# A change to a kernel

A Trainium2 kernel in raw Bass. Each change is traced through the code before it is run; then its result is given, and at the end why.

## The inputs

From the reference program:

~~~python
kernel_name = 'mk_adj_preln_d4_adj_r2_f03cf6'
~~~

The reference program's inputs, by name, type and shape:

~~~text
x: float32 [4096, 128]
adj: float32 [4096, 4096]
L0_gnn_W: float32 [128, 128]
L0_gnn_b: float32 [128]
L1_gnn_W: float32 [128, 128]
L1_gnn_b: float32 [128]
L2_gnn_weight: float32 [128, 128]
L2_gnn_a_l: float32 [128]
L2_gnn_a_r: float32 [128]
L2_gnn_b: float32 [128]
L3_gnn_gat_W: float32 [3, 128, 128]
L3_gnn_gat_a: float32 [3, 256, 1]
L3_gnn_edge_Wih: float32 [384, 128]
L3_gnn_edge_Whh: float32 [384, 128]
L3_gnn_edge_bih: float32 [384]
L3_gnn_edge_bhh: float32 [384]
L3_gnn_node_Wih: float32 [384, 128]
L3_gnn_node_Whh: float32 [384, 128]
L3_gnn_node_bih: float32 [384]
L3_gnn_node_bhh: float32 [384]
~~~

## The kernel

This version passes the check below. Parts that the changes do not touch are left out, as marked.

~~~python
import itertools
from contextlib import ExitStack
import concourse.bass as bass
from concourse import mybir
from concourse.alu_op_type import AluOpType as ALU
ACT = mybir.ActivationFunctionType
AX = mybir.AxisListType
F32 = mybir.dt.float32
F32R = mybir.dt.float32r
BF16 = mybir.dt.bfloat16
I32 = mybir.dt.int32
FP8 = mybir.dt.float8e4
P = 128
N = 4096
T = N // P
W = 512
C = N // W
Q = W // P
G = T // Q
UNIT = Q * W
HEADS = 3
# ... lines 22 to 26 left out
WINDOWS = P // (3 * HEADS)
STEP = 120.0
LIFT = 78.0
VCOLS = 3 * HEADS * WINDOWS
ECOLS = 3 * 2 * HEADS + 1
EPAD = 32
WHOLE = 1
SCORES = 2 * HEADS
RING_EDGE = 6
RING_OUT = 4
MASKS = 4
MLOADS = 8
HIGHS = 3
# ... lines 40 to 42 left out
GBUFS = 3
WINDOW_MIN = 2.3e-19
ROUND = 12582912.0
LN_STEPS = {"deg": 5, "agg0": 6, "agg1": 6, "gat": 11}
LN_ROOT = {"deg": 3, "agg0": 4, "agg1": 4, "gat": 9}
GAT_TAKEN = 5
# ... lines 49 to 55 stand in the diff
    if isinstance(c, int):
        return slice(step * c + off, step * c + off + size)
    return bass.ds(c * step + off, size)
class Steps:
    def __init__(self, eng, sem, k, c):
        self.eng, self.sem, self.k, self.base, self.n = eng, sem, k, c * k, 0
    def inc(self, instruction):
        self.n += 1
        instruction.then_inc(self.sem, 1)
    def link(self, instruction):
        self.inc(instruction)
        self.eng.wait_ge(self.sem, self.base + self.n)
    def done(self):
        assert self.n == self.k, (self.sem, self.n)
# ... lines 70 to 73 left out
def build(nc, x_d, rows_d, cols_d, diag_d, w_d, gru_d, col_d, row_d, masks_d, lines_d, out_d):
    with ExitStack() as ctx:
# ... lines 76 to 84 left out
        ring = sb("ring", [P, G * UNIT])
# ... lines 86 to 129 left out
        e6 = sb("e6", [P, T * SCORES])
# ... lines 131 to 135 left out
        wconst = sb("wconst", [P, 2 * WINDOWS])
        inv32 = sb("inv32", [P, 1])
        shift = sb("shift", [P, HEADS * WINDOWS])
# ... lines 139 to 156 left out
        SP = 7680
# ... lines 158 to 165 left out
        made = [plus_minus(work, b) for b in range(MASKS - 1)] + [plus_minus(temps, 3)]
        sums_sb = hn[:, :]
        signs = [b[:, 0:UNIT // 4] for b in (hT, outT)]
        SPLIT = (Q - WHOLE) * W
        def edge_hi(n):
            first = (MASKS - 1) * UNIT // 2 + (n % HIGHS) * SPLIT
            return a_hi[:, first:first + SPLIT]
        kept = [plus_minus(ring[:, RING_OUT * UNIT:G * UNIT], b) for b in range(MLOADS)]
        VB = Q * HEADS * WINDOWS
        dsum, dok, dwin = (hn[:, i * VB:(i + 1) * VB] for i in range(3))
# ... lines 176 to 181 stand in the diff
            b = n % GROUPS
            size = HEADS * W
            if b < 5:
                return work[:, b * size:(b + 1) * size]
            if b < 7:
                return reg3[:, (b - 5) * size:(b - 4) * size]
# ... lines 188 to 209 left out
        s_ln, s_root, s_hturn, s_hT, s_proj, s_pkeep = (
            {p: sem(f"{p}_{what}") for p in NODE}
# ... lines 212 to 217 left out
        PASSES = ("agg0", "agg1", "gat", "edge", "norm", "out")
        s_mm = {p: sem(f"{p}_unit_multiplied") for p in PASSES}
        s_sum, s_turn = ({p: sem(f"{p}_{what}") for p in ("agg0", "agg1", "edge", "norm")}
# ... lines 221 to 223 left out
        s_gmm = s_mm["gat"]
        s_hkept = sem("gat_h_kept")
        s_fix = {p: sem(f"{p}_diagonal_cleared") for p in ("edge", "out")}
# ... lines 227 to 229 left out
        s_stored = [sem(f"masks_stored{b}") for b in range(MASKS)]
        s_mload = [sem(f"masks_loaded{b}") for b in range(MLOADS)]
        s_ee, s_prep, s_ptop, s_vexp = sem("edge_steps"), sem("prep_steps"), sem("prep_top"), sem("prep_exp")
# ... lines 233 to 240 left out
        s_src, s_gm, s_ga, s_gv, s_ct, s_res = ({p: sem(f"{p}_{what}") for p in ("edge", "out")}
# ... lines 242 to 244 left out
        def hold(eng):
            eng.sem_inc(s_passed, 1)
        SLOTS = {"agg0": G, "agg1": G, "gat": G, "edge": RING_EDGE, "out": RING_OUT}
        arrival, landed = {}, [0] * G
        for p in SLOTS:
# ... lines 250 to 255 stand in the diff
        def ring_at(p, g, off=0, size=UNIT, c=0):
            slot = (c * G + g) % SLOTS[p]
            return slice(slot * UNIT + off, slot * UNIT + off + size)
        def unit_read(p, n):
            return (s_y, (n + 1) * Q) if p == "out" else (s_mm[p], n + 1)
# ... lines 261 to 265 left out
        def _(sp):
            sp.dma_start(x[:, :].rearrange("p (t f) -> p t f", f=P),
                         x_d.rearrange("(t p) f -> p t f", p=P)).then_inc(s_xin, 16)
            for dst, src in ((wts, w_d), (cols, col_d), (rows, row_d), (gru, gru_d), (diag, diag_d)):
                sp.dma_start(dst[:, :], src).then_inc(s_const, 16)
            for s in range(4):
                sp.dma_start(ring[:, s * N:(s + 1) * N], rows_d[s * P:(s + 1) * P, :]).then_inc(s_rows[s], 16)
            with sp.Fori(1, C) as c:
                for s in range(4):
                    sp.wait_ge(s_degd, c * 4 + (s - 3))
                    sp.wait_ge(s_dega, c * 4 + (s - 3))
                    sp.dma_start(ring[:, s * N:(s + 1) * N], rows_d[at(c, W, s * P, P), :]).then_inc(s_rows[s], 16)
            user = {}
            def load(p, n):
                slot = n % SLOTS[p]
                if slot in user:
                    sp.wait_ge(*unit_read(*user[slot]))
                else:
                    sp.wait_ge(s_degd, T - 3 + slot // 2)
                    sp.wait_ge(s_dega, T - 3 + slot // 2)
                user[slot] = (p, n)
                sp.dma_start(ring[:, slot * UNIT:(slot + 1) * UNIT],
                             cols_d[n * P:(n + 1) * P, :]).then_inc(s_unit[slot], 16)
            def store_masks(n):
# ... lines 290 to 302 stand in the diff
                    load(p, n)
            for n in range(RING_EDGE):
                load("edge", n)
            for n in range(C * G):
                store_masks(n)
                if n + RING_EDGE < C * G:
# ... lines 309 to 315 stand in the diff
            def spread(first_row, c, dst):
                return sp.dma_start(dst.rearrange("p (k i) -> p k i", k=HEADS),
                                    lines_d[first_row:first_row + HEADS, c * W:(c + 1) * W].unsqueeze(0)
                                    .to_broadcast([P, HEADS, W]))
            def load_guards(c):
                sp.wait_ge(s_line, 16 * (c + 1))
                if c > 1:
                    sp.wait_ge(s_clamp, (c - 1) * T)
                    sp.wait_ge(s_relu, (c - 1) * T)
                spread(0, c, guards_at(c)).then_inc(s_guards[c % 2], 16)
            def load_dens(c):
                if c:
                    sp.wait_ge(s_nk, HEADS * c)
# ... lines 329 to 335 stand in the diff
            for n in range(RING_OUT, C * G):
                load("out", n)
                if n % G == 6:
                    c = n // G
                    load_dens(c)
                    if c and c + 1 < C:
                        load_guards(c + 1)
        @block.gpsimd
        def _(pool):
# ... lines 345 to 350 left out
        def _(act):
# ... lines 352 to 354 left out
            def keep_hT(p, c, first, func):
                act.wait_ge(s_hturn[p], c + 1)
                if not first:
                    act.wait_ge(s_proj[p], c)
                elif p != "deg":
                    act.wait_ge(s_proj[NODE[NODE.index(p) - 1]], C)
                act.activation(hT[:, :], bank[3][:, :], func).then_inc(s_hT[p], 1)
            def deg_body(c, first):
                for s in range(4):
                    act.wait_ge(s_rows[s], c * 16 + 16)
                    if s or not first:
                        act.wait_ge(s_dega, c * 4 + s)
                    act.activation(work[:, 0:N // 2], ring[:, s * N + N // 2:(s + 1) * N], ACT.Copy,
# ... lines 368 to 370 left out
                    if s == 2:
                        keep_hT("deg", c, first, ACT.Relu)
# ... lines 373 to 375 left out
            def project_keep(p, c):
# ... lines 377 to 380 left out
                else:
                    act.activation(xw[:, at(c, Q, 0, Q), 0:P], bank[4][:, :].rearrange("p (q f) -> p q f", q=Q), ACT.Copy)
                    act.activation(reg4[:, at(c, W, 0, W)], bank[5][:, :], ACT.Copy,
                                   scale=1 - SLOPE).then_inc(s_pkeep_act, 1)
            def exponentials(first, end):
                act.wait_ge(s_pkeep["agg1"], end // Q)
                v = elr[:, 2 * first:2 * end].rearrange("p (t h) -> p h t", h=2)
                tiles_ = slice(first, end)
                act.activation(el02[:, tiles_], v[:, 0, :], ACT.Exp, scale=SLOPE).then_inc(s_e02, 1)
                act.activation(er02[:, tiles_], v[:, 1, :], ACT.Copy, scale=SLOPE).then_inc(s_e02, 1)
                act.activation(er08[:, tiles_], v[:, 1, :], ACT.Copy, scale=1 - SLOPE).then_inc(s_e02, 1)
            for p in ("agg0", "agg1"):
# ... lines 393 to 397 left out
                def keep_sum(p, c):
                    act.wait_ge(s_mm[p], c * G)
                    if c > 1:
                        act.wait_ge(s_turn[p], c - 1)
                    elif p == "agg1":
                        act.wait_ge(s_bnturn, C)
                    act.activation(outT[:, :], bank[(c - 1) % 2][:, :], ACT.Copy).then_inc(s_sum[p], 1)
                for c in range(C):
                    for g in range(G):
# ... lines 407 to 417 left out
                        if g >= 4 or c:
                            act.wait_ge(s_mm[p], c * G + (g - 3))
                        elif p == "agg1":
                            act.wait_ge(s_mm["agg0"], G * C - 3 + g)
                        elif g == 0:
                            act.wait_ge(s_dega, T)
                        act.activation(a_hi[:, (g % 4) * UNIT:(g % 4 + 1) * UNIT],
                                       ring[:, ring_at(p, g)], ACT.Copy).then_inc(s_ahi[p], 1)
# ... lines 426 to 435 left out
            def store_hT(c):
                act.wait_ge(s_hturn["gat"], c)
                act.activation(reg2[:, at(c, W, -W, W)], bank[3][:, :], ACT.Copy).then_inc(s_hT["gat"], 1)
# ... lines 439 to 441 left out
            for c in range(C):
                for g in range(G):
# ... lines 444 to 464 left out
                    else:
                        act.wait_ge(s_mm["agg1"], G * C - 3 + n)
# ... lines 467 to 471 left out
                    act.activation(gunit(n)[:, 0:2 * W], gunit(n)[:, 0:2 * W], ACT.Exp).then_inc(s_gexp, 1)
                    act.wait_ge(s_grelu, 2 * (n + 1))
                    for q in (2, 3):
                        m, y = g * Q + q, gunit(n)[:, q * W:(q + 1) * W]
                        act.activation(y, y, ACT.Exp, bias=er02[:, m:m + 1]).then_inc(s_gexp, 1)
# ... lines 477 to 488 left out
            def high_parts(n):
                c, g = n // G, n % G
                if n == 0:
                    act.wait_ge(s_mm["gat"], G * C)
                    act.wait_ge(s_gy, G * C)
                if c == 0:
                    act.wait_ge(s_hkept, g + 1)
                    act.activation(h_hi[:, g * W:(g + 1) * W], reg1[:, g * W:(g + 1) * W],
                                   ACT.Copy).then_inc(s_hhi, 1)
                if n >= HIGHS:
                    act.wait_ge(s_mm["edge"], n - HIGHS + 1)
                act.activation(edge_hi(n), ring[:, ring_at("edge", g, WHOLE * W, SPLIT, c=c)],
                               ACT.Copy).then_inc(s_ehi, 1)
# ... lines 502 to 509 left out
            def keep_edge(c):
                act.wait_ge(s_mm["edge"], c * G)
# ... lines 512 to 515 left out
                act.activation(sums_sb, bank[(c - 1) % 2][:, :], ACT.Copy).then_inc(s_sum["edge"], 1)
                if c > 1:
                    act.wait_ge(s_gm["edge"], c - 1)
                act.activation(e_temps[0], bank[2 + (c - 1) % 2][:, :], ACT.Copy).then_inc(s_src["edge"], 1)
            def gates(p, c):
                gr, gz = (e_temps if p == "edge" else n_temps)[1:3]
                b = 4 * PARTS.index(p)
                act.wait_ge(s_gm[p], c)
                if c > 1:
                    act.wait_ge(s_gv[p], (c - 1) * CELL_STEPS)
                act.activation(gr, bank[5][:, :], ACT.Tanh, bias=gb[:, b:b + 1], scale=0.5)
                act.activation(gz, bank[6][:, :], ACT.Tanh, bias=gb[:, b + 1:b + 2], scale=0.5).then_inc(s_ga[p], 1)
# ... lines 528 to 531 left out
            for c in range(C):
                for g in range(G):
# ... lines 534 to 539 left out
                        candidate("edge", c - 1)
                    if c and g == 1:
                        keep_edge(c)
                    if c and g == 7:
                        gates("edge", c)
                    if n + 2 < C * G:
# ... lines 546 to 557 stand in the diff
                if c > 1:
                    act.wait_ge(s_turn["norm"], c - 1)
                act.activation(outT[0:VCOLS, :], bank[(c - 1) % 2][0:VCOLS, :], ACT.Copy).then_inc(s_sum["norm"], 1)
            def guards(c):
                act.wait_ge(s_ne, (c - 1) * NORM_STEPS + NORM_EXP)
                act.activation(gd[:, 5 * Q * HEADS:6 * Q * HEADS], gd[:, 4 * Q * HEADS:5 * Q * HEADS],
                               ACT.Exp).then_inc(s_nexp, 1)
            def guard_rows(c):
# ... lines 566 to 568 left out
                act.activation(linebuf[:, :], bank[3 if c < C else 0][0:SCORES, :], ACT.Copy).then_inc(s_nrow, 1)
# ... lines 570 to 576 left out
            def keep_edge_support(c):
# ... lines 578 to 580 left out
                act.activation(n_temps[0], bank[0][:, :], ACT.Copy, scale=1.0 / HEADS).then_inc(s_src["out"], 1)
# ... lines 582 to 585 left out
            def first_clamps(n):
# ... lines 587 to 591 left out
                elif n >= 5:
                    act.wait_ge(s_mm["norm"], G * C)
# ... lines 594 to 598 left out
            for c in range(C):
                for t in range(T):
# ... lines 601 to 607 left out
                    if c and t == 17:
                        gates("out", c)
# ... lines 610 to 617 left out
                    act.activation(tiles(n), tiles(n), ACT.Exp, scale=-1.0).then_inc(s_exp, 1)
            keep_edge_support(C)
            gates("out", C)
# ... lines 621 to 624 left out
        def _(dve):
            def spread(ap, n, axis=2):
                shape = [P, ap.shape[1]]
                shape.insert(axis, n)
                return ap.unsqueeze(axis).to_broadcast(shape)
            s = Steps(dve, s_dc, 2, 0)
            dve.memset(inv32[:, :], 1.0 / 32)
            for b in range(WINDOWS):
                dve.memset(wconst[:, b:b + 1], STEP * b + LIFT)
                dve.memset(wconst[:, WINDOWS + b:WINDOWS + b + 1], float(WINDOWS - b))
            dve.wait_ge(s_pc, 3)
            dve.tensor_scalar(offdiag[:, :], ident[:, :], -1.0, 1.0, ALU.mult, ALU.add)
            dve.tensor_copy(ident_r[:, :], ident[:, :])
            s.inc(dve.tensor_reduce(select[:, :], ident[:, :].rearrange("p (q m) -> p m q", q=Q)[:, 0:ECOLS, :],
                                    AX.X, ALU.add))
            dve.wait_ge(s_const, 16 * 5)
            for cell in range(2):
                bi, bh = 9 + 6 * cell, 12 + 6 * cell
                dve.tensor_tensor(gb[:, 4 * cell:4 * cell + 2], cols[:, bi:bi + 2], cols[:, bh:bh + 2], ALU.add)
# ... lines 644 to 648 left out
            s = Steps(dve, s_dw, 2, 0)
            s.inc(dve.tensor_scalar(gb_v, gb_v, 0.5, None, ALU.mult))
            dve.wait_ge(s_pw, 1)
            dve.tensor_copy(wlr[:, :], bank[7][:, 0:2])
            dve.tensor_copy(wel[:, :], bank[7][:, 0:1].to_broadcast([P, P]))
            dve.tensor_copy(wa[:, :].rearrange("p (h k) -> p h k", h=2),
                            bank[7][:, 2:2 + SCORES].rearrange("p (k h) -> p h k", h=2))
            s.inc(dve.tensor_copy(b2all[:, :], bank[6][:, 0:P]))
# ... lines 657 to 659 left out
            def norm_in(s, c):
# ... lines 661 to 667 left out
                s.inc(dve.tensor_scalar(rstd[:, 0:Q], mv[:, 1:2 * Q:2], EPS, None, ALU.add))
            def norm_out(s, p, c, cc):
                dve.wait_ge(s_root[p], cc)
                s.link(dve.reciprocal(rstd[:, 2 * Q:3 * Q], rstd[:, Q:2 * Q]))
                for q in range(Q):
                    last = dve.tensor_scalar(hn[:, q * P:(q + 1) * P], x[:, at(c, W, q * P, P)],
                                             mv[:, 2 * q:2 * q + 1], rstd[:, 2 * Q + q:2 * Q + q + 1],
                                             ALU.subtract, ALU.mult)
                return last
            dve.wait_ge(s_xin, 16)
            def deg_body(c, first):
                s = Steps(dve, s_ln["deg"], LN_STEPS["deg"], c)
                for t in range(4):
# ... lines 681 to 688 left out
                    dve.tensor_reduce(degp[:, at(c, 2 * Q, 2 * t, 1)], ring[:, t * N:t * N + N // 2],
                                      AX.X, ALU.add).then_inc(s_degd, 1)
# ... lines 691 to 719 left out
            def bn_norm(g):
                if g:
                    dve.wait_ge(s_bnturn, g)
                dve.tensor_scalar(outT[:, :], reg3[:, g * W:(g + 1) * W], bnmv[:, 0:1], bnmv[:, 5:6],
                                  ALU.subtract, ALU.mult).then_inc(s_bnnorm, 1)
# ... lines 725 to 740 left out
            for p in ("agg0", "agg1"):
# ... lines 742 to 751 left out
                for c in range(C):
# ... lines 753 to 755 left out
                    for g in range(G):
# ... lines 757 to 770 left out
                        dve.tensor_tensor(a_lo[:, ring_at(p, g)], ring[:, ring_at(p, g)],
                                          a_hi[:, (g % 4) * UNIT:(g % 4 + 1) * UNIT].bitcast(F32),
                                          ALU.subtract).then_inc(s_alo[p], 1)
# ... lines 774 to 782 left out
            def clear_tables():
                dve.wait_ge(s_mm["agg1"], G * C)
# ... lines 785 to 787 left out
            def gat_nodes_in(c, s):
                e = el02[:, at(c, Q, -Q, Q)]
                dve.wait_ge(s_mm["gat"], c * G)
# ... lines 791 to 833 left out
            def gat_max(n):
# ... lines 835 to 840 left out
                else:
                    dve.wait_ge(s_mm["agg1"], G * C - 3 + n)
# ... lines 843 to 849 left out
            for c in range(C):
                s = Steps(dve, s_ln["gat"], LN_STEPS["gat"], c - 1)
                for g in range(G):
# ... lines 853 to 874 left out
                    dve.scalar_tensor_tensor(y, y, 0.0, gunit(n), ALU.not_equal, ALU.mult).then_inc(s_gy, 1)
            def clear_diagonal(p, g):
                for q in range(Q):
                    z = ring[:, ring_at(p, g, q * W + q * P, P, c=g)]
                    last = dve.tensor_tensor(z, z, offdiag[:, :], ALU.mult)
# ... lines 880 to 886 left out
            def masks(n):
                b = n % MASKS
                if n >= MASKS:
                    dve.wait_ge(s_mm["edge"], n - MASKS + 1)
                    dve.wait_ge(s_stored[b], 16 * (n // MASKS))
# ... lines 892 to 901 left out
            def low_parts(n):
                c, g = n // G, n % G
                if c == 0:
                    dve.wait_ge(s_hhi, g + 1)
                    dve.tensor_tensor(h_lo[:, g * W:(g + 1) * W], reg1[:, g * W:(g + 1) * W],
                                      h_hi[:, g * W:(g + 1) * W].bitcast(F32), ALU.subtract).then_inc(s_hlo, 1)
                dve.wait_ge(s_ehi, n + 1)
                rest = ring_at("edge", g, WHOLE * W, SPLIT, c=c)
                dve.tensor_tensor(a_lo[:, rest], ring[:, rest], edge_hi(n).bitcast(F32),
                                  ALU.subtract).then_inc(s_elo, 1)
            def edge_nodes(c):
                s = Steps(dve, s_ee, EDGE_STEPS, c - 1)
# ... lines 914 to 917 left out
                s.link(dve.tensor_tensor(es, es, ev[:, :, SCORES:2 * SCORES], ALU.add))
                dve.tensor_copy(cnt[:, at(c, Q, -Q, Q)].unsqueeze(2), ev[:, :, ECOLS - 1:ECOLS])
                s.link(dve.tensor_tensor(es, es, ev[:, :, 0:SCORES], ALU.add))
                ec = e6[:, at(c, Q * SCORES, -Q * SCORES, Q * SCORES)]
                s.link(dve.scalar_tensor_tensor(ec, esum[:, :], SLOPE, esum[:, :], ALU.mult, ALU.max))
                s.done()
            def cell_in(p, c, s):
# ... lines 925 to 927 left out
                s.link(dve.tensor_scalar(gr, gr, 0.5, 0.5, ALU.mult, ALU.add))
                s.link(dve.scalar_tensor_tensor(gt, bank[7][:, :], gb[:, b + 3:b + 4], gr, ALU.add, ALU.mult))
                s.inc(dve.scalar_tensor_tensor(gt, bank[4][:, :], gb[:, b + 2:b + 3], gt, ALU.add, ALU.add))
            def cell_end(p, c, s):
                gr, gz, gn, gt, cells = (e_temps if p == "edge" else n_temps)[1:6]
                dve.wait_ge(s_ga[p], c * 2)
                s.link(dve.tensor_tensor(gr, reg2[:, at(c, W, -W, W)], gn, ALU.subtract))
                s.link(dve.scalar_tensor_tensor(gr, gz, 1.0, gr, ALU.add, ALU.mult))
                if c > 1:
                    dve.wait_ge(s_ct[p], c - 1)
                s.inc(dve.scalar_tensor_tensor(cells, gr, 0.5, gn, ALU.mult, ALU.add))
                s.done()
            def result(p, c):
                dve.wait_ge(s_ct[p], c)
                if p == "out" and c > 1:
                    dve.wait_ge(s_store, (c - 1) * 16)
                for q in range(Q):
                    xq = x[:, at(c, W, q * P - W, P)]
                    dst = xq if p == "edge" else res[:, q * P:(q + 1) * P]
                    last = dve.scalar_tensor_tensor(dst, bank[5][:, q * P:(q + 1) * P],
                                                    diag[:, at(c, Q, q - Q, 1)], xq, ALU.mult, ALU.add)
# ... lines 949 to 952 left out
            s = Steps(dve, s_ln["gat"], LN_STEPS["gat"], C - 1)
# ... lines 954 to 958 left out
            for c in range(C):
                if c > 1:
                    s = Steps(dve, s_gv["edge"], CELL_STEPS, c - 2)
# ... lines 962 to 974 left out
                        result("edge", c - 1)
                    if n + 2 < C * G:
                        masks(n + 2)
                    clear(n + 3)
            s = Steps(dve, s_gv["edge"], CELL_STEPS, C - 2)
            cell_in("edge", C - 1, s)
# ... lines 981 to 987 stand in the diff
            s.inc(dve.tensor_reduce(top[:, HEADS:HEADS + 1], cnt[:, :], AX.X, ALU.max))
            dve.wait_ge(s_ptop, 1)
            H4 = HEADS + 1
            s.link(dve.tensor_reduce(top[0:H4, 4:5], bank[2][0:H4, 0:P], AX.X, ALU.max))
            s.inc(dve.tensor_scalar(top[0:H4, 8:8 + H4], ident[0:H4, 0:H4], top[0:H4, 4:5], None, ALU.mult))
            dve.wait_ge(s_ptop, 2)
            dve.tensor_scalar(flag[0:1, 0:1], bank[2][0:1, P + HEADS:P + H4], 0.0, None, ALU.is_gt).then_inc(s_flag, 1)
            s.link(dve.tensor_scalar(top[:, 12:12 + HEADS], bank[2][:, P:P + HEADS], ROUND, None, ALU.add))
            s.link(dve.tensor_scalar(c0[:, 0:HEADS], top[:, 12:12 + HEADS], ROUND, 1.0, ALU.subtract, ALU.add))
            s.link(dve.tensor_scalar(c0[:, HEADS:2 * HEADS], c0[:, 0:HEADS], -1.0, None, ALU.mult))
            s.link(dve.tensor_scalar(c0[:, 2 * HEADS:3 * HEADS], c0[:, 0:HEADS], -(STEP * WINDOWS + LIFT), None, ALU.add))
            for k in range(HEADS):
                last = dve.tensor_scalar(shift[:, k * WINDOWS:(k + 1) * WINDOWS], wconst[:, 0:WINDOWS],
                                         c0[:, HEADS + k:HEADS + k + 1], None, ALU.add)
            s.link(last)
            for k, ne in enumerate((ne0, ne1)):
                dve.tensor_scalar(ne[:, :].unsqueeze(2),
                                  e6[:, :].rearrange("p (t e) -> p t e", e=SCORES)[:, :, k:k + 1],
                                  -1.0, None, ALU.mult)
            ev = e6[:, :].rearrange("p (t e) -> p t e", e=SCORES)
            dve.tensor_tensor(d_e[:, :].rearrange("p (t e) -> p t e", e=HEADS), ev[:, :, 0:HEADS],
                              ev[:, :, HEADS:SCORES], ALU.subtract)
# ... lines 1010 to 1039 stand in the diff
            cell_end("edge", C, s)
            def norm_nodes_in(c, s):
                def g_at(i):
                    return gd[:, i * Q * HEADS:(i + 1) * Q * HEADS]
                def win(a):
                    return a.rearrange("p (n b) -> p n b", b=WINDOWS)
                dve.wait_ge(s_turn["norm"], c)
                vv = bank[2 if c < C else 0][:, 0:Q * VCOLS].rearrange("p (t v) -> p t v", v=VCOLS)
                dv = dsum.rearrange("p (t v) -> p t v", v=KW)
                s.link(dve.tensor_scalar(dv, vv[:, :, 2 * KW:3 * KW], 1 / MASK_VALUE, None, ALU.mult))
                for part in (1, 0):
                    s.link(dve.scalar_tensor_tensor(dv, vv[:, :, part * KW:(part + 1) * KW], 1 / MASK_VALUE, dv,
                                                    ALU.mult, ALU.add))
                s.link(dve.tensor_scalar(dok, dsum, WINDOW_MIN, None, ALU.is_ge))
                s.link(dve.tensor_tensor(win(dwin), win(dok), spread(wconst[:, WINDOWS:2 * WINDOWS], Q * HEADS, 1), ALU.mult))
                s.link(dve.tensor_reduce(g_at(0), win(dwin), AX.X, ALU.max))
                s.link(dve.tensor_tensor(win(dsel), win(dwin), spread(g_at(0), WINDOWS), ALU.is_equal))
                s.link(dve.tensor_tensor(dsel, dsel, dok, ALU.mult))
                s.link(dve.tensor_tensor(dsel, dsel, dsum, ALU.mult))
                s.link(dve.tensor_reduce(g_at(1), win(dsel), AX.X, ALU.add))
                s.link(dve.tensor_scalar(g_at(2), g_at(0), STEP, None, ALU.mult))
                g2 = g_at(2).rearrange("p (t k) -> p t k", k=HEADS)
                s.link(dve.tensor_tensor(g2, g2, spread(c0[:, 2 * HEADS:3 * HEADS], Q, 1), ALU.add))
                s.link(dve.tensor_scalar(g_at(3), g_at(1).bitcast(I32), LN2 / 2 ** 23, 0.1 - 127 * LN2,
                                         ALU.mult, ALU.add))
                s.link(dve.tensor_tensor(g_at(6), g_at(2), g_at(3), ALU.add))
                s.inc(dve.tensor_tensor(g_at(4), g_at(2), g_at(6), ALU.subtract))
            def norm_nodes_out(c, s):
# ... lines 1068 to 1070 left out
                s.link(dve.tensor_tensor(g_at(0), g_at(1), g_at(5), ALU.mult))
                s.link(dve.tensor_scalar(g_at(0), g_at(0), 1.0e-30, None, ALU.max))
                if c > 1:
                    dve.wait_ge(s_nturn, c - 1)
                nv = nr[:, :].rearrange("p (t e) -> p t e", e=SCORES)
                dve.tensor_copy(nv[:, :, 0:HEADS], g_at(6).rearrange("p (t k) -> p t k", k=HEADS))
                s.inc(dve.reciprocal(nv[:, :, HEADS:SCORES], g_at(0).rearrange("p (t k) -> p t k", k=HEADS)))
                s.done()
# ... lines 1079 to 1085 stand in the diff
            def take_chunk(c):
                dve.wait_ge(s_used, c * T)
                dve.wait_ge(s_dens, 16 * c)
                if c > 1:
                    dve.wait_ge(s_es, c - 1)
                for k in range(HEADS):
                    dve.tensor_tensor(nk[:, k * W:(k + 1) * W], bank[1 + k][:, :],
                                      rden[:, k * W:(k + 1) * W], ALU.mult).then_inc(s_nk, 1)
            def clamps(n, negatives):
# ... lines 1095 to 1099 left out
                elif n >= 5:
                    dve.wait_ge(s_mm["norm"], G * C)
                s = Steps(dve, s_slow, SLOW_STEPS, n)
                if negatives:
                    if n == 0:
                        dve.wait_ge(s_mm["norm"], G * C)
# ... lines 1106 to 1111 left out
                for k in range(0 if negatives else on_act(t), HEADS):
                    arg = guard(c, k)
                    if negatives:
                        s.link(dve.scalar_tensor_tensor(slow, nmask, d_e[:, t * HEADS + k:t * HEADS + k + 1],
                                                        arg, ALU.mult, ALU.add))
                        arg = slow
                    last = dve.tensor_scalar(tiles(n)[:, k * W:(k + 1) * W], arg,
                                             e6[:, t * SCORES + k:t * SCORES + k + 1], 0.0, ALU.subtract, ALU.max)
# ... lines 1120 to 1122 left out
            def out_pass(negatives):
                for n in range(AHEAD):
                    clamps(n, negatives)
                for c in range(C):
                    s = Steps(dve, s_gv["out"], CELL_STEPS, c - 1)
                    for t in range(T):
# ... lines 1129 to 1138 left out
                        dve.tensor_tensor(tv, tv, spread(ring[:, ring_at("out", g, q * W, W)], HEADS, 1),
                                          ALU.mult).then_inc(s_y, 1)
                        if c == 0 and t == 6:
                            sn = Steps(dve, s_ne, NORM_STEPS, C - 1)
# ... lines 1143 to 1159 left out
            s = Steps(dve, s_gv["out"], CELL_STEPS, C - 1)
# ... lines 1161 to 1164 left out
        def _(pe):
# ... lines 1166 to 1177 left out
            def turn_h(p, c):
# ... lines 1179 to 1181 left out
                elif p != "deg":
# ... lines 1183 to 1188 left out
            def project(p, c):
# ... lines 1190 to 1197 left out
                elif p == "agg0":
# ... lines 1199 to 1201 left out
                elif p == "agg1":
# ... lines 1203 to 1229 left out
            def turn_sum(p, c, m=P):
# ... lines 1231 to 1237 left out
                turn(bank[0 if p == "norm" and c == C else 2], outT, m).then_inc(s_turn[p], 1)
# ... lines 1239 to 1244 left out
            for p in ("agg0", "agg1"):
# ... lines 1246 to 1252 left out
                for c in range(C):
                    acc = bank[c % 2]
                    for g in range(G):
# ... lines 1256 to 1278 left out
                        last.then_inc(s_mm[p], 1)
# ... lines 1280 to 1290 left out
            for c in range(C):
                if c > 1:
                    pe.wait_ge(s_ln["gat"], (c - 2) * LN_STEPS["gat"] + GAT_TAKEN)
                elif c == 1:
# ... lines 1295 to 1320 left out
            def edge_unit(n):
                c, g, b = n // G, n % G, n % MASKS
                eacc, nacc = bank[c % 2], bank[2 + c % 2]
                if g == 0:
# ... lines 1325 to 1327 left out
                    elif c == 1:
# ... lines 1329 to 1334 left out
                for table, mask in ((sp_all, made[b][0]), (sm_all, made[b][1])):
                    for q in range(Q):
                        t = g * Q + q
                        pe.matmul(eacc[q * EPAD:(q + 1) * EPAD, :], table[:, t * EPAD:(t + 1) * EPAD],
                                  mask[:, q * W:(q + 1) * W], start=g == 0 and table is sp_all,
                                  stop=g == G - 1 and table is sm_all)
                for q in range(Q):
                    t = g * Q + q
                    part, tile = ring_at("edge", g, q * W, W, c=c), slice(t * P, (t + 1) * P)
                    if q < WHOLE:
                        pe.matmul(nacc[:, :], reg1[:, tile], ring[:, part], start=t == 0, stop=False)
# ... lines 1346 to 1350 left out
                    pe.matmul(nacc[:, :], h_hi[:, tile], a_lo[:, part], start=False, stop=False)
                    last = pe.matmul(nacc[:, :], h_lo[:, tile], hi, start=False, stop=t == T - 1)
                last.then_inc(s_mm["edge"], 1)
# ... lines 1354 to 1361 left out
            def gates(p, c):
                pe.wait_ge(s_src[p], c)
                if c > 1:
                    pe.wait_ge(s_res[p], c - 1)
                if p == "edge":
                    pe.wait_ge(s_ee, c * EDGE_STEPS)
                src, h, cell = (e_temps if p == "edge" else n_temps)[0], reg2[:, at(c, W, -W, W)], PARTS.index(p)
                for gate, b in ((0, 5), (1, 6)):
                    pe.matmul(bank[b][:, :], gate_w(cell, 0, gate), src, start=True, stop=False)
                    pe.matmul(bank[b][:, :], gate_w(cell, 1, gate), h, start=False, stop=True)
                pe.matmul(bank[7][:, :], gate_w(cell, 1, 2), h, start=True, stop=True)
                pe.matmul(bank[4][:, :], gate_w(cell, 0, 2), src, start=True, stop=True).then_inc(s_gm[p], 1)
            def turn_cells(p, c):
                pe.wait_ge(s_gv[p], c * CELL_STEPS)
                turn(bank[5], (e_temps if p == "edge" else n_temps)[5]).then_inc(s_ct[p], 1)
            for c in range(C):
                for g in range(G):
# ... lines 1379 to 1387 left out
                    if c and g == 4:
                        gates("edge", c)
            turn_cells("edge", C - 1)
            turn_edge(C)
            pe.wait_ge(s_prep, 1)
            pe.wait_ge(s_src["edge"], C)
            pe.transpose(bank[2][0:HEADS + 1, 0:P], top[:, 0:HEADS + 1], ident[:, :]).then_inc(s_ptop, 1)
            pe.wait_ge(s_prep, 3)
            pe.matmul(bank[2][:, P:P + HEADS + 1], ones[0:HEADS + 1, :], top[0:HEADS + 1, 8:9 + HEADS],
                      start=True, stop=True).then_inc(s_ptop, 1)
            gates("edge", C)
# ... lines 1399 to 1405 left out
                last.then_inc(s_nturn, 1)
            for c in range(C):
                if c > 1:
                    pe.wait_ge(s_sum["norm"], c - 1)
                else:
                    pe.wait_ge(s_sum["edge"], C)
# ... lines 1412 to 1427 stand in the diff
                    if c and g == 6:
                        turn_rows(c)
            def heads(c):
                pe.wait_ge(s_nk, HEADS * c)
                if c > 1:
                    pe.wait_ge(s_src["out"], c - 1)
                else:
                    pe.wait_ge(s_sum["norm"], C)
# ... lines 1436 to 1439 left out
            for c in range(C):
                for g in range(G):
                    for q in range(Q):
                        t = g * Q + q
                        h = reg1[:, t * P:(t + 1) * P]
                        for k in range(HEADS):
                            if t == 0 and c:
                                pe.wait_ge(s_nk, HEADS * (c - 1) + k + 1)
                            if t == 0 and c == 0 and k == 0:
                                pe.wait_ge(s_sum["norm"], C)
# ... lines 1450 to 1456 left out
                    if c == 0 and g == 0:
                        turn_sum("norm", C, VCOLS)
# ... lines 1459 to 1462 left out
                    if c and g == 2:
                        gates("out", c)
# ... lines 1465 to 1467 left out
            gates("out", C)
# ... lines 1469 to 1509 left out
~~~

## The check

Each version is built for the chip and then run in the instruction-level simulator with its race detector on. The run must end, and the outputs must be finite and agree with the reference within bounds. A version can fail by a data race, a semaphore race, a deadlock, NaN or inf, wrong values, a read of memory that it has not written, or a refusal by the build. The simulator fills memory that was never written with NaN and refuses most reads of bytes that still belong to an earlier tile.

## Change 1, to the kernel above

~~~diff
--- before.py
+++ after.py
@@ -49,7 +49,7 @@
 U_STEPS = 7
 EDGE_STEPS = 4
 NORM_STEPS, NORM_SUMS, NORM_EXP = 18, 3, 15
-PREP_HEAD, PREP_SIGN, PREP_PARTS = 9, 8, 2
+PREP_HEAD, PREP_PARTS, PREP_STEPS, PREP_ACT = 9, 2, 10, 8
 SLOW_STEPS = 2 * HEADS
 CELL_A, CELL_STEPS = 3, 6
 def at(c, step, off, size):
@@ -176,6 +176,14 @@
         dsel = hT[:, 0:VB]
         VT = T * HEADS * WINDOWS
         vtmp = [work[:, i * VT:(i + 1) * VT] for i in range(3)]
+        KW = HEADS * WINDOWS
+        TP = T // PREP_PARTS
+        def vparts(sign):
+            half = VT // PREP_PARTS
+            return [a[:, sign * half:(sign + 1) * half] for a in vtmp]
+        def vtable(sign, part, piece):
+            return (vp, vm)[sign].rearrange("p (t v) -> p t v", v=VCOLS)[:, part * TP:(part + 1) * TP,
+                                                                        piece * KW:(piece + 1) * KW]
         vp = reg3[:, 0:T * VCOLS // 2].bitcast(BF16)
         vm = reg3[:, N // 2:N // 2 + T * VCOLS // 2].bitcast(BF16)
         def tiles(n):
@@ -250,6 +258,11 @@
             for n in range(C * G):
                 landed[n % SLOTS[p]] += 16
                 arrival[p, n] = landed[n % SLOTS[p]]
+        def mask_load(n):
+            if n < MLOADS:
+                return n % MASKS, 16 * (n // MASKS + 1)
+            b = n % MLOADS
+            return b, 16 * (n // MLOADS + (2 if b < MASKS else 0))
         def loaded(p, c, g):
             n = c * G + g
             return s_unit[n % SLOTS[p]], arrival[p, n]
@@ -290,13 +303,15 @@
                 sp.wait_ge(s_made, n + 1)
                 sp.dma_start(masks_d[n * P:(n + 1) * P, :], made[n % MASKS][2]).then_inc(s_stored[n % MASKS], 16)
             def load_masks(n):
-                b = n % MLOADS
-                if n >= MLOADS:
+                b, _ = mask_load(n)
+                if n < MASKS:
+                    sp.wait_ge(s_mm["edge"], C * G)
+                elif n < MLOADS + MASKS and b < MASKS:
+                    sp.wait_ge(s_mm["norm"], n - MASKS + 1)
+                elif n < MLOADS + MASKS:
+                    sp.wait_ge(s_ct["edge"], C)
+                else:
                     sp.wait_ge(s_mm["norm"], n - MLOADS + 1)
-                elif b < MLOADS // 2:
-                    sp.wait_ge(s_mm["edge"], C * G)
-                else:
-                    sp.wait_ge(s_ct["edge"], C)
                 sp.dma_start(kept[b][2], masks_d[n * P:(n + 1) * P, :]).then_inc(s_mload[b], 16)
             for p in ("agg0", "agg1", "gat"):
                 for n in range(C * G):
@@ -309,7 +324,7 @@
                     load("edge", n + RING_EDGE)
             for b in range(MASKS):
                 sp.wait_ge(s_stored[b], 16 * (C * G // MASKS))
-            for n in range(MLOADS // 2):
+            for n in range(MASKS):
                 load_masks(n)
             for n in range(RING_OUT):
                 load("out", n)
@@ -329,7 +344,7 @@
                 else:
                     sp.wait_ge(s_mm["norm"], G * C)
                 spread(HEADS, c, rden).then_inc(s_dens, 16)
-            for n in range(MLOADS // 2, C * G):
+            for n in range(MASKS, C * G):
                 load_masks(n)
             load_guards(0)
             load_guards(1)
@@ -546,12 +561,18 @@
                         sign_of(n + 2)
             candidate("edge", C - 1)
             keep_edge(C)
-            for i in range(2 * PREP_PARTS):
-                act.wait_ge(s_prep, PREP_HEAD + i * PREP_SIGN + 2)
-                act.activation(vtmp[1][:, 0:VT // PREP_PARTS], vtmp[1][:, 0:VT // PREP_PARTS],
-                               ACT.Exp).then_inc(s_vexp, 1)
-                if i == 1:
-                    gates("edge", C)
+            for part in range(PREP_PARTS):
+                first = PREP_HEAD + part * PREP_STEPS
+                for sign in range(2):
+                    act.wait_ge(s_prep, first + 3 + sign)
+                    _, capped, _ = vparts(sign)
+                    act.activation(capped, capped, ACT.Exp).then_inc(s_vexp, 1)
+                for piece, sign in itertools.product(range(3), range(2)):
+                    act.wait_ge(s_prep, first + 5 + 2 * piece + sign)
+                    _, _, rest = vparts(sign)
+                    act.activation(vtable(sign, part, piece), rest.rearrange("p (t v) -> p t v", v=KW),
+                                   ACT.Copy).then_inc(s_vexp, 1)
+            gates("edge", C)
             candidate("edge", C)
             def keep_norm(c):
                 act.wait_ge(s_mm["norm"], c * G)
@@ -981,7 +1002,7 @@
             cell_end("edge", C - 1, s)
             result("edge", C - 1)
             edge_nodes(C)
-            s = Steps(dve, s_prep, PREP_HEAD + 2 * PREP_PARTS * PREP_SIGN, 0)
+            s = Steps(dve, s_prep, PREP_HEAD + PREP_PARTS * PREP_STEPS, 0)
             dve.wait_ge(s_ee, C * EDGE_STEPS)
             dve.tensor_reduce(top[:, 0:HEADS], e6[:, :].rearrange("p (t h k) -> p k t h", h=2, k=HEADS),
                               AX.XY, ALU.max)
@@ -1010,30 +1031,31 @@
             dve.wait_ge(s_mm["edge"], G * C)
             for b in range(MASKS):
                 dve.wait_ge(s_stored[b], 16 * (C * G // MASKS))
-            KW = HEADS * WINDOWS
             s.link(dve.memset(top[:, 16:17], 0.0))
-            for part, sign in itertools.product(range(PREP_PARTS), range(2)):
-                v = (vp, vm)[sign]
-                span = slice(part * T // PREP_PARTS, (part + 1) * T // PREP_PARTS)
-                mine = [a[:, 0:VT // PREP_PARTS] for a in vtmp]
-                TP = T // PREP_PARTS
-                e_v = e6[:, :].rearrange("p (t h k) -> p t h k", h=2, k=HEADS)
-                arg, capped, rest = (a.rearrange("p (t v) -> p t v", v=KW) for a in mine)
-                parts = [v.rearrange("p (t v) -> p t v", v=VCOLS)[:, span, i * KW:(i + 1) * KW] for i in range(3)]
-                for k in range(HEADS):
-                    last = dve.tensor_tensor(arg[:, :, k * WINDOWS:(k + 1) * WINDOWS],
-                                             e_v[:, span, sign, k:k + 1].to_broadcast([P, TP, WINDOWS]),
-                                             shift[:, k * WINDOWS:(k + 1) * WINDOWS].unsqueeze(1)
-                                             .to_broadcast([P, TP, WINDOWS]), ALU.add)
-                s.link(last)
-                s.inc(dve.tensor_scalar(mine[1], mine[0], LIFT, None, ALU.min))
-                dve.wait_ge(s_vexp, 2 * part + sign + 1)
-                s.link(dve.scalar_tensor_tensor(mine[2], mine[0], LIFT, mine[1], ALU.is_le, ALU.mult))
-                s.link(dve.tensor_copy(parts[0], rest))
-                s.link(dve.tensor_tensor(rest, rest, parts[0], ALU.subtract))
-                s.link(dve.tensor_copy(parts[1], rest))
-                s.link(dve.tensor_tensor(rest, rest, parts[1], ALU.subtract))
-                s.link(dve.tensor_copy(parts[2], rest))
+            e_v = e6[:, :].rearrange("p (t h k) -> p t h k", h=2, k=HEADS)
+            for part in range(PREP_PARTS):
+                span = slice(part * TP, (part + 1) * TP)
+                first = PREP_HEAD + part * PREP_STEPS
+                for sign in range(2):
+                    arg = vparts(sign)[0].rearrange("p (t v) -> p t v", v=KW)
+                    for k in range(HEADS):
+                        last = dve.tensor_tensor(arg[:, :, k * WINDOWS:(k + 1) * WINDOWS],
+                                                 e_v[:, span, sign, k:k + 1].to_broadcast([P, TP, WINDOWS]),
+                                                 shift[:, k * WINDOWS:(k + 1) * WINDOWS].unsqueeze(1)
+                                                 .to_broadcast([P, TP, WINDOWS]), ALU.add)
+                    s.inc(last)
+                for sign in range(2):
+                    arg, capped, _ = vparts(sign)
+                    dve.wait_ge(s_prep, first + 1 + sign)
+                    s.inc(dve.tensor_scalar(capped, arg, LIFT, None, ALU.min))
+                for sign in range(2):
+                    arg, capped, rest = vparts(sign)
+                    dve.wait_ge(s_vexp, part * PREP_ACT + 1 + sign)
+                    s.inc(dve.scalar_tensor_tensor(rest, arg, LIFT, capped, ALU.is_le, ALU.mult))
+                for piece, sign in itertools.product(range(2), range(2)):
+                    rest = vparts(sign)[2].rearrange("p (t v) -> p t v", v=KW)
+                    dve.wait_ge(s_vexp, part * PREP_ACT + 3 + 2 * piece + sign)
+                    s.inc(dve.tensor_tensor(rest, rest, vtable(sign, part, piece), ALU.subtract))
             s.done()
             s = Steps(dve, s_gv["edge"], CELL_STEPS, C - 1)
             cell_in("edge", C, s)
@@ -1079,7 +1101,7 @@
             for c in range(1, C):
                 s = Steps(dve, s_ne, NORM_STEPS, c - 1)
                 norm_nodes_in(c, s)
-                if c == 1:
+                if c == 2:
                     result("edge", C)
                 norm_nodes_out(c, s)
             negative = dve.value_load(flag[0:1, 0:1], min_val=0, max_val=1)
@@ -1412,16 +1434,17 @@
                 for g in range(G):
                     n = c * G + g
                     if c == 0 and g % (G // PREP_PARTS) == 0:
-                        pe.wait_ge(s_prep, PREP_HEAD + (g // (G // PREP_PARTS) + 1) * 2 * PREP_SIGN)
-                    pe.wait_ge(s_mload[n % MLOADS], 16 * (n // MLOADS + 1))
+                        pe.wait_ge(s_vexp, (g // (G // PREP_PARTS) + 1) * PREP_ACT)
+                    b, count = mask_load(n)
+                    pe.wait_ge(s_mload[b], count)
                     for q in range(Q):
                         t = g * Q + q
-                        for table, mask in ((vp, kept[n % MLOADS][0]), (vm, kept[n % MLOADS][1])):
+                        for table, mask in ((vp, kept[b][0]), (vm, kept[b][1])):
                             last = pe.matmul(bank[c % 2][0:VCOLS, :], table[:, t * VCOLS:(t + 1) * VCOLS],
                                              mask[:, q * W:(q + 1) * W], start=t == 0 and table is vp,
                                              stop=t == T - 1 and table is vm)
                     last.then_inc(s_mm["norm"], 1)
-                    if c == 0 and g == 3:
+                    if c == 1 and g == 0:
                         turn_cells("edge", C)
                     if c and g == 0:
                         turn_sum("norm", c, VCOLS)
~~~

### Trace

**1. Hunks, in order.**
- Constants: `PREP_SIGN` goes; `PREP_STEPS` = 10 and `PREP_ACT` = 8 arrive.
- Views: `vparts` halves each `vtmp` array in `work`; `vtable` views pieces of `vp`/`vm` in `reg3`.
- `mask_load(n)`: new slot and count on `s_mload`.
- `load_masks`: new slots and waits on `s_mm["edge"]`, `s_mm["norm"]` and `s_ct["edge"]`.
- Early mask loads: `MLOADS // 2` is spelled `MASKS`, still 4. The later range starts at 4 as before.
- ACT prep: Exp plus the copies into the bf16 tables, all on `s_vexp`. `gates("edge", C)` follows both parts.
- DVE prep: interleaved by sign, 10 increments per part, with the table copies gone.
- `result("edge", C)` moves from c == 1 to c == 2.
- PE: the table wait is on `s_vexp`; mask slots come from `mask_load`; `turn_cells("edge", C)` moves from unit 3 to after unit 8.

**2. DVE and ACT prep counts.** HEAD is 9. In part 0, DVE increments 10, 11 (args), 12, 13 (min), 14, 15 (rest) and 16 to 19 (subtracts). ACT Exp waits for `first + 3 + sign` = 12, 13, which are the min results. Copies wait for `first + 5 + 2 * piece + sign`: 14, 15 for piece 0, 16, 17 for piece 1, 18, 19 for piece 2. Each is the producer of the `rest` it reads. ACT increments `s_vexp` 1, 2 (Exp) and 3 to 8 (copies). DVE waits for 1, 2 before `rest` and 3, 4, 5, 6 before the subtracts. Part 1 has first = 19, `s_prep` ends at 29 and `s_vexp` at 16. `Steps` is given 9 + 2 * 10 = 29. No cycle: each wait names an earlier item of the alternation.

**3. Same-engine reads on DVE.** The Trainium skill's VectorE page says the DRAIN does not make a same-engine read-after-write safe. Does every such read have a wait? `arg` is read after `wait_ge(s_prep, first + 1 + sign)`. `capped` passes through ACT. The in-place subtract reads `rest` behind `s_vexp` 3 or more, itself behind the `s_prep` of that `rest`. The second subtract waits for `s_vexp` 5 + sign, and ACT raised that after `s_prep` 16 + sign. All ordered.

**4. Reuse between parts.** Does part 1 overwrite `rest` while ACT still copies piece 2 of part 0? The part 1 write waits for `s_vexp` 9 + sign, and these are completions after the part 0 copies at 7 and 8. `capped` in part 1 is written after DVE has waited for part 0's Exp. `arg` was last read by DVE itself, in the `rest` instructions (`s_prep` 14, 15), and DVE has since waited for `s_vexp` 3 to 6, which ACT raised after waiting for those. Both signs have disjoint halves of 432 columns. Reuse is sound.

**5. Table readers and first writers.** ACT writes `reg3` only after `s_prep` 14, and DVE reached that after `dve.wait_ge(s_mm["edge"], G * C)` and the `s_stored` waits. PE waits for `s_vexp` 8 at unit 0 and 16 at unit 4. Part 0 covers tiles 0 to 15, units 0 to 3. The rearranged shapes are [P, 16, 27] on both sides, and an fp32 to bf16 Copy in SBUF is an ordinary ACT output.

**6. Mask slot counts.** n = 0..3: slots 0..3, count 16. n = 4..7: the same slots, count 32. n = 8..11: `b` = 0..3, 16 * (1 + 2) = 48. n = 12..15: slots 4..7, count 16 * 1 = 16. n = 16: slot 0, 64. n = 20: slot 4, 32. n = 63: slot 7, 16 * 7 = 112, its seventh load. The counts match the number of DMAs per slot, and the PE uses the same `b`.

**7. Slot reuse waits.** n = 4 waits for norm 1, unit 0 done with slot 0. n = 8 takes the same branch and waits for norm 5, unit 4 done. n = 11 waits for 8. n = 16 goes to `else` and waits for 9, unit 8 done. Reuse of a mask slot by a mask is ordered, and no two DMAs on one slot's semaphore are in flight across a wait.

**8. First use of slots 4..7.** Which load first takes them, and under which wait? It is n = 12. The tests run: `n < MASKS` false; `n < MLOADS + MASKS and b < MASKS` is 12 < 12, false; `elif n < MLOADS + MASKS` is again 12 < 12, false. So n = 12 falls to `else` and waits only for `s_mm["norm"]` >= 5. Every n from 4 to 11 has `b` below 4, so `sp.wait_ge(s_ct["edge"], C)` is never issued. Before the change n = 4..7 issued it as the first loads of these slots.

**9. What that wait protected.** `kept` covers `ring[:, RING_OUT * UNIT:G * UNIT]`, 4 units shared by 8 masks, so slots 4..7 fill ring units 6 and 7. The edge ring has `RING_EDGE` = 6 units, leaving those two free during the edge pass. `s_ct["edge"]` is raised by `turn(bank[5], (e_temps ...)[5])`, the last read of the edge cell temporaries. The definition of `e_temps` is left out, but the old split (low slots wait for the edge matmuls, high slots for the last edge cell turn) fits only temporaries lying in units 6 and 7.

**10. Is there another order?** SP runs in order, so load 12 also follows load 11's wait, norm >= 8: units 0..7 finished. On PE, `turn_cells("edge", C)` now stands after unit 8, so its read of `e_temps[5]` is not covered by norm 8. That turn waits for `s_gv["edge"]` = C * CELL_STEPS. On ACT, `gates("edge", C)` writes `e_temps[1:3]` after its last `s_vexp` increment. On DVE, `cell_in` and `cell_end` for C run after `s.done()`. PE units 4..7 need only `s_vexp` 16 and their masks. No wait in units 0..7 names `s_ga`, `s_gv` or `s_ct`. DMA 12 into the `kept` area can therefore run beside the ACT and DVE cell writes and the PE transposing read. Loads 13..15 wait for 6, 7, 8, already met.

**11. Could it deadlock instead?** Unit 8 needs mask 8, behind norm 5. `turn_cells` needs DVE's cell, which needs `s_gm`, issued by PE before the norm loop. SP does not wait for `s_ct` at all. No cycle.

**12. The moved result.** `result("edge", C)` at c == 2 waits for `s_ct["edge"]` C, raised after unit 8. DVE at c = 1 waits for `s_turn["norm"]` 1, issued after `turn_cells` in PE order, and its cell work is already done. Printed lines show no other writer of bank 5 until the out gates. It closes.

**13. Weighing.** The prep rewrite and the mask counts hold. The dead branch leaves the first DMAs into mask slots 4..7 unordered with the last edge cell's temporaries. The one inference is where `e_temps` lies, and the removed wait supports it strongly. The race detector should report this before any value is compared; corrupted values would be the secondary effect. The forecast is a data race between mask load 12 (or 13 to 15) and the edge cell's accesses.

Verdict before the run: it fails with a data race (chance of passing: 9 in 100).

### Result

The version failed with a data race.

~~~text
RaceCondition: Single-core race (core 0)
WRITE(ring) without proper synchronization with prior op READ(ring) which is DVE instruction #1570, but this WRITE is only synchronized with DVE instructions through #1564. The current op is SDMA packets on HWDGE queue of SP (qSPDynamicHW) engines 0,1,2,3,4,5,6,7,8,9,10,11,12,13,14,15 (#374 on engine 0).
Prior Instruction I-7084 : DVE TensorScalarPtr wait:S[edge_cell_turned]>=7 out=[dt.float32@ring_set+14848:[[16384, 128], [1, 512]]] in=[dt.float32@ring_set+12800:[[16384, 128], [1, 512]], 0.5, dt.float32@ring_set+13824:[[16384, 128], [1, 512]]] op0=AluOpType.mult reverse0=False op1=AluOpType.add reverse1=False apply_transpose=False is_tensor_scalar_addr=False is_scalar_tensor_tensor=True is_tensor_tensor_scan=False negate_second_output=False  update:S[edge_gates_steps]++1
Current Instruction I-798 :  SP DMACopy wait:S[norm_unit_multiplied]>=5 out=[dt.float8e4@ring_set+49152:[[65536, 128], [1, 4096]]] in=[dt.float8e4@masks_set+6291456:[[4096, 128], [1, 4096]]] queue=qSPDynamicHW mode=Copy oob_is_err=True cce_op=AluOpType.bypass single_packet=False ant_dge_precooked=True  update:S[masks_loaded4]+=16
~~~

## Trying a fix

Step 8 found this fault. Mask load 12 is the DMA at `ring_set+49152` (byte 12288 * 4, slot 4) from `masks_set+6291456` (12 * 128 * 4096), waiting only for `norm_unit_multiplied` 5. DVE #1570 reads element 12800 inside that slot. Loads 12 to 15 must regain the wait on `s_ct["edge"]`.

~~~diff
--- before.py
+++ after.py
@@ -309,5 +309,5 @@
                 elif n < MLOADS + MASKS and b < MASKS:
                     sp.wait_ge(s_mm["norm"], n - MASKS + 1)
-                elif n < MLOADS + MASKS:
+                elif n < 2 * MLOADS:
                     sp.wait_ge(s_ct["edge"], C)
                 else:
~~~

Loads 4 to 11 keep the branch before it, so the new bound selects exactly 12 to 15, and load 16 still waits for norm 9. The last cell turn covers the temporaries' accesses. SP has issued loads 8 to 11 before it waits, and `turn_cells("edge", C)` follows unit 8, so no cycle forms. What remains is a fault hidden by the first, such as one around the moved `result("edge", C)`; the printed order speaks against it. Chance of passing: 86 in 100.

The patched version passed the check.

The run confirms that waiting for the last edge cell turn removes the reported race and that no deadlock follows; the patched version was not run on a chip. The patch cures the fault: it revives the dead `s_ct["edge"]` wait. It gives up only the overlap of mask loads 12 to 15, and the loads behind them on SP, with the last edge cell. The early reuse of slots 0 to 3 stays.

## Why change 1 failed

The deciding rule is in the code and the message: a DMA that overwrites bytes must be ordered after the earlier reads and writes of them. Before the change, loads 4 to 7 were the first into the high mask slots, and each waited for `s_ct["edge"]` to reach `C`. A chip can be harmed too, since the Trainium skill's architecture overview calls unsynced concurrent access to the same memory a real hazard.

The trace in hindsight. The forecast was right. Step 8 decided it by running n = 12 through the branches, and step 10 showed that norm >= 8 does not cover the last cell. Two steps hold false numbers, with no effect on the verdict. Step 4: "disjoint halves of 432 columns"; `WINDOWS` is 128 // 9 = 14, `KW` is 42, `VT` is 32 * 42 = 1344, and a half is 672. Step 5: "[P, 16, 27]"; the shape is [P, 16, 42]. Step 9 inferred the place of `e_temps` from left-out lines; the message settles it, with temporaries at 12800, 13824 and 14848, in mask slots 4, 5 and 6. Step 12 rested on printed lines only, and the patched version keeps that move and passes.

To carry over. When a change renumbers buffer slots and keeps a wait behind chained range tests, run the first load of each slot through the branches, and check that this wait, or another that covers the memory's previous user, is still reached.
